# A change to a kernel

A Trainium2 kernel in raw Bass for eight cores. Each change is traced through the code before it is run; then its result is given, and at the end why.

## The inputs

From the reference program:

~~~python
kernel_name = 'mk_adaln_d1_jaxref_1024_7e81a6'
def setup_inputs(seed: int = 0):
    np.random.seed(seed)
    _w = jnp.asarray
    def _L0_attn_setup():
        import jax, jax.numpy as jnp
        import numpy as np
        K_HEADS = 16
        key = jax.random.key(seed)
        k1, k2 = jax.random.split(key)
        z = jax.random.normal(k1, (2, 2048, 1024), dtype=jnp.float32)
        W_qkv = jax.random.normal(k2, (3072, 1024), dtype=jnp.float32) * (1.0 / np.sqrt(1024))
        return {'z': z, 'W_qkv': W_qkv}
    _L0_attn_in = _L0_attn_setup()
    def _L0_ffn_setup():
        import jax, jax.numpy as jnp
        import numpy as np
        HIDDEN = 1024
        INNER = 4096
        def _weight_quant(w):
            scale = 1.0 / jnp.clip(jnp.mean(jnp.abs(w)), 1e-05)
            wq = jnp.clip(jnp.round(w * scale), -1.0, 1.0) / scale
            return w + jax.lax.stop_gradient(wq - w)
        def _act_quant(x):
            scale = 127.0 / jnp.clip(jnp.max(jnp.abs(x), axis=-1, keepdims=True), 1e-05)
            xq = jnp.clip(jnp.round(x * scale), -128.0, 127.0) / scale
            return x + jax.lax.stop_gradient(xq - x)
        def _bitlinear(x, w):
            return jnp.einsum('bsi,oi->bso', _act_quant(x), _weight_quant(w))
        key = jax.random.key(seed)
        k0, k1, k2, k3 = jax.random.split(key, 4)
        x = jax.random.normal(k0, (4, 2048, HIDDEN), dtype=jnp.float32)
        w_gate = jax.random.normal(k1, (INNER, HIDDEN), dtype=jnp.float32) / np.sqrt(HIDDEN)
        w_up = jax.random.normal(k2, (INNER, HIDDEN), dtype=jnp.float32) / np.sqrt(HIDDEN)
        w_down = jax.random.normal(k3, (HIDDEN, INNER), dtype=jnp.float32) / np.sqrt(INNER)
        return {'x': x, 'w_gate': w_gate, 'w_up': w_up, 'w_down': w_down}
    _L0_ffn_in = _L0_ffn_setup()
    _L0_c = _w((lambda *s: np.random.randn(*s).astype(np.float32) * 0.05)(8, 1024))
    _L0_wmod = _w((lambda *s: np.random.randn(*s).astype(np.float32) * 0.05)(1024, 6 * 1024) * (1024 ** -0.5))
    _d = {
        "L0_attn_z": _L0_attn_in["z"],
        "L0_attn_W_qkv": _L0_attn_in["W_qkv"],
        "L0_ffn_w_gate": _L0_ffn_in["w_gate"],
        "L0_ffn_w_up": _L0_ffn_in["w_up"],
        "L0_ffn_w_down": _L0_ffn_in["w_down"],
        "L0_c": _L0_c,
        "L0_wmod": _L0_wmod,
    }
    _x0 = _d["L0_attn_z"]
    _d["L0_attn_z"] = jax.random.normal(jax.random.fold_in(jax.random.key(seed), 1), (8, 2048, 1024), dtype=_x0.dtype)
    del _x0
    return _d
~~~

## The kernel

This version passes the check below. Parts that the changes do not touch are left out, as marked.

~~~python
import numpy as np
import concourse.bass as bass
import concourse.mybir as mybir
from collections import deque
from concourse.bass_utils import run_bass_kernel_spmd
F32 = mybir.dt.float32
BF16 = mybir.dt.bfloat16
I32 = mybir.dt.int32
FP8 = mybir.dt.float8e4
AF = mybir.ActivationFunctionType
ALU = mybir.AluOpType
AX = mybir.AxisListType.X
D, T, NH, DH, NI = 1024, 2048, 16, 64, 4096
NP = NH // 2
NDB = D // 128
RND = 1.5 * 2.0 ** 23
EPS = 1e-5
ROOT = float(127 << 22)
TOP = 320.0
NPT = 8
class Lane:
    def __init__(self, nc, eng, name):
        self.e = eng
        self.sem = nc.alloc_semaphore("done_" + name)
        self.n = 0
        self.seen = {}
    def did(self, ins):
        ins.then_inc(self.sem, 1)
        self.n += 1
        return (self.sem, self.n)
    def need(self, *toks):
        for tok in toks:
            if tok is None:
                continue
            sem, val = tok
            if self.seen.get(id(sem), 0) < val:
                self.e.wait_ge(sem, val)
                self.seen[id(sem)] = val
class Flow:
    def __init__(self, nc, name):
        self.sem = nc.alloc_semaphore("dma_" + name)
        self.n = 0
    def go(self, lane, out, in_, **kw):
        lane.e.dma_start(out=out, in_=in_, **kw).then_inc(self.sem, 16)
        self.n += 16
        return (self.sem, self.n)
    def tok(self):
        return (self.sem, self.n) if self.n else None
def build_nc():
    nc = bass.Bass("TRN2", target_bir_lowering=False)
    PE, V = Lane(nc, nc.tensor, "pe"), Lane(nc, nc.vector, "dve")
    S, G = Lane(nc, nc.scalar, "act"), Lane(nc, nc.gpsimd, "pool")
    Y = Lane(nc, nc.sync, "sp")
    def din(name, shape, dt=F32):
        return nc.dram_tensor(name, shape, dt, kind="ExternalInput").ap()
# ... lines 56 to 58 left out
    wmod_d = din("wmodT", [6 * D, D])
    wqk_d = din("wqk", [NP * 128, 2048])
    wv_d = din("wv", [4 * 128, 2048])
    wg_d = din("wg", [128, 32768])
# ... lines 63 to 69 left out
    x2_d = nc.dram_tensor("x2d", [4 * NP * 128, 512], F32, kind="Internal").ap()
    td_d = nc.dram_tensor("td", [128, 32768], FP8, kind="Internal").ap()
    out_d = nc.dram_tensor("outT", [D, T], F32, kind="ExternalOutput").ap()
    base = -(-nc.sbuf_base // 32) * 32
    KB = 1024
    def at(name, kb, shape, dt):
        return nc.alloc_sbuf_tensor_at(name, shape, dt, offset=base + int(kb * KB))[:]
# ... lines 77 to 80 left out
    cst = at("cst_s", 1.5, [128, 4], F32)
    modv = at("modv", 1.53125, [128, 48], F32)
    avec = at("avec", 1.71875, [128, 8], F32)
    bvec = at("bvec", 1.75, [128, 8], F32)
    gav = at("gav", 1.78125, [128, 8], F32)
    gbv = at("gbv", 1.8125, [128, 8], F32)
# ... lines 87 to 112 left out
    PT = [at("PT%d" % i, o + 2 * i, [128, 1024], BF16) for i in range(NPT)]
# ... lines 114 to 153 left out
    psS = nc.alloc_psum_tensor("psS", [128, 2048], F32)[:]
    psV = nc.alloc_psum_tensor("psV", [128, 1024], F32)[:]
    psA, psD = psV[:, 0:512], psV[:, 512:1024]
    psP = nc.alloc_psum_tensor("psP", [128, 1024], F32)[:]
    def bankS(i):
        return psS[:, i * 512:(i + 1) * 512]
    def bankP(i):
        return psP[:, i * 512:(i + 1) * 512]
# ... lines 162 to 175 left out
    def mod_load(k):
        b = k % 6
        Y.need(wm_free[b])
        wm_tok[k] = f_wm[b].go(Y, wm[b], wmod_d[k * 128:(k + 1) * 128, :])
    mj = {"t": None}
    def mod_dot(k):
        b = k % 6
        V.need(wm_tok[k], t_silc, mj["t"])
        t = V.did(V.e.scalar_tensor_tensor(mjunk, wm[b], 1.0, cB, ALU.mult, ALU.mult,
                                           accum_out=modv[:, k:k + 1]))
        mj["t"] = wm_free[b] = modt[k] = t
    def gate_vec(dst, col):
        src = modv[:, col:col + 8]
        tq, uq = gtmp[:, 0:8], gtmp[:, 8:16]
        V.need(modt[col + 7], gate_vec_t[0])
        a = V.did(V.e.tensor_scalar(tq, src, 0.25, None, ALU.max))
        b = V.did(V.e.tensor_scalar(uq, src, -0.25, None, ALU.min))
        c_ = V.did(V.e.tensor_scalar(dst, src, 0.0, None, ALU.is_ge))
        V.need(b)
        d_ = V.did(V.e.tensor_sub(tq, tq, uq))
        V.need(d_)
        e_ = V.did(V.e.tensor_mul(dst, dst, tq))
        V.need(e_)
        gate_vec_t[0] = V.did(V.e.tensor_add(dst, dst, uq))
        return gate_vec_t[0]
    gate_vec_t = [None]
    p_free = [None, None]
    p_next = [0]
    p_one = [False]
    def take_bank(b=None):
        if b is None:
            b = 1 if p_one[0] else p_next[0] % 2
            p_next[0] += 1
        PE.need(p_free[b])
        return b
    jobs = deque()
    job_state = {"cur": None, "due": 0.0}
    def job(n, needs, mm, after, cost):
        jobs.append((n, needs, mm, after))
        job_state["due"] += cost
    def run_jobs(budget):
        used = 0.0
        while used < budget:
            if job_state["cur"] is None:
                if not jobs:
                    return used
                n, needs, mm, after = jobs.popleft()
                needs()
                job_state["cur"] = [n, 0, mm, after, take_bank()]
            cur = job_state["cur"]
            ins, cost = cur[2](cur[1], bankP(cur[4]))
            cur[1] += 1
            used += cost
            job_state["due"] -= cost
            if cur[1] == cur[0]:
                tok = PE.did(ins)
                p_free[cur[4]] = cur[3](bankP(cur[4]), tok)
                job_state["cur"] = None
        return used
    f_wqk = [Flow(nc, "wqk%d" % i) for i in range(2)]
    f_wv = Flow(nc, "wv")
    wqk_tok, wv_tok = {}, {}
    wqk_free, wv_free = [None, None], [None]
    def load_wqk(c):
        G.need(wqk_free[c % 2])
        wqk_tok[c] = f_wqk[c % 2].go(G, wqk[c % 2], wqk_d[c * 128:(c + 1) * 128, :])
    def load_wv(p):
        G.need(wv_free[0])
        wv_tok[p] = f_wv.go(G, wv, wv_d[p * 128:(p + 1) * 128, :])
    exp_tok, s_tok, av_tok = {}, {}, {}
    k_tok, q_tok, v_tok = {}, {}, {}
    sq_free = [None, None]
    sq_n = [0]
    km_tok = {}
    def half(hd):
        return slice(64 * hd, 64 * hd + 64)
    def job_qk(c, w, n):
        wt = wqk[c % 2]
        if w:
            dst = [Kz[c % 2][h][half(h), n * 512:(n + 1) * 512] for h in range(2)]
            reader = s_tok.get((c - 2) * 64 + 63)
        else:
            dst = [Qz[(4 * c + n) % 3][h][half(h), :] for h in range(2)]
            reader = s_tok.get((4 * c + n - 3) * 16 + 15)
        sb = sq_n[0] % 2
        sq_n[0] += 1
        st = {}
        def needs():
            PE.need(wqk_tok[c])
        def mm(i, bank):
            return PE.e.matmul(bank, wt[:, (w * 8 + i) * 128:(w * 8 + i + 1) * 128],
                               hA[:, i * T + n * 512:i * T + (n + 1) * 512],
                               start=(i == 0), stop=(i == 7)), 1.0
        def after(bank, tok):
            wqk_free[c % 2] = tok
            S.need(tok, sq_free[sb])
            st["sq"] = S.did(S.e.activation(sqn[sb], bank, AF.Square))
            V.need(st["sq"], reader, ones_tok)
            V.did(V.e.tensor_copy(dst[0], bank[half(0), :]))
            t = V.did(V.e.tensor_copy(dst[1], bank[half(1), :]))
            if w:
                k_tok[(c, n)] = t
            return t
        job(8, needs, mm, after, 8.0)
        def needs_n():
            PE.need(st["sq"])
        def mm_n(i, bank):
            return PE.e.matmul(bank, bswap, sqn[sb], start=True, stop=True), 1.0
        def after_n(bank, tok):
            sq_free[sb] = tok
            V.need(tok)
            if w:
                t = V.did(V.e.reduce_max(nkm[:, n:n + 1], bank, axis=AX))
                if n == 3:
                    V.need(t)
                    a = V.did(V.e.reduce_max(nkm[:, 4:5], nkm[:, 0:4], axis=AX))
                    V.need(a)
                    a = V.did(V.e.tensor_scalar(nkm[:, 5:6].bitcast(I32),
                                                nkm[:, 4:5].bitcast(I32), 0.5, ROOT,
                                                ALU.mult, ALU.add))
                    V.need(a)
                    km_tok[c] = V.did(V.e.tensor_scalar(nkm[:, 6 + c % 2:7 + c % 2], nkm[:, 5:6],
                                                        -1.0, None, ALU.mult))
                return t
            t = V.did(V.e.tensor_scalar(yrt.bitcast(I32), bank.bitcast(I32), 0.5, ROOT,
                                        ALU.mult, ALU.add))
            V.need(t, km_tok[c])
            col = nkm[:, 6 + c % 2:7 + c % 2]
            qz = Qz[(4 * c + n) % 3]
            V.did(V.e.tensor_scalar(qz[0][64:65, :], yrt[64:65, :], col[64:65, :], TOP,
                                    ALU.mult, ALU.add))
            q_tok[(c, n)] = V.did(V.e.tensor_scalar(qz[1][0:1, :], yrt[0:1, :], col[0:1, :], TOP,
                                                    ALU.mult, ALU.add))
            return t
        return lambda: job(1, needs_n, mm_n, after_n, 1.0)
    def job_v(p, u):
        def needs():
            PE.need(wv_tok[p])
        def mm(i, bank):
            k, db = i // 8, i % 8
            kt = 2 * u + k
            return PE.e.matmul(bank[:, k * 256:(k + 1) * 256],
                               hA[:, db * T + kt * 128:db * T + (kt + 1) * 128],
                               wv[:, db * 256:(db + 1) * 256],
                               start=(db == 0), stop=(db == 7)), 0.5
        def after(bank, tok):
            wv_free[0] = tok
            for j in range(2):
                c = 2 * p + j
                V.need(tok, av_tok.get((c - 3) * 64 + 63), ones_tok)
                dst = Vt[c % 3][:, u * 512:(u + 1) * 512].rearrange(
                    "p (k h e) -> p k h e", k=2, h=2)[:, :, :, 0:64]
                src = bank.rearrange("p (k j h e) -> p k j h e", k=2, j=2, h=2)[:, :, j, :, :]
                t = V.did(V.e.tensor_copy(dst, src))
                v_tok[(c, u)] = t
            return t
        job(16, needs, mm, after, 8.0)
    for i in range(3):
        G.did(G.e.memset(Vt[i], 1.0))
    for i in range(3):
        for h in range(2):
            G.did(G.e.memset(Qz[i][h], 0.0))
    for i in range(2):
        for h in range(2):
            ones_tok = G.did(G.e.memset(Kz[i][h], 0.0))
            G.need(ones_tok)
            row = 64 * (1 - h)
# ... lines 343 to 349 left out
    def x_load(t):
        Y.need(x_free[t % 8])
        x_tok[t] = f_x[t % 8].go(Y, xin[t % 8], x_d[t * 128:(t + 1) * 128, :])
# ... lines 353 to 359 left out
    def stats(n):
# ... lines 361 to 369 left out
        mu4 = bass.AP(bnm.tensor, 0, [[8, 128], [2, 4]])
        sd = S.did(S.e.activation(rstd[:, 0:4], var4, AF.Sqrt, bias=cst[:, 0:1]))
        V.need(sd, norm_t.get(n - 1))
        rs = V.did(V.e.reciprocal(rstd[:, 4:8], rstd[:, 0:4]))
        V.need(rs)
        bns_t[0] = stat_t[n] = V.did(V.e.scalar_tensor_tensor(
            rstd[:, 8:12], mu4, -1.0, rstd[:, 4:8], ALU.mult, ALU.mult))
    def normalize(n):
        S.need(stat_t[n])
        for i in range(4):
            xs = xin[(n * 4 + i) % 8]
            norm_t[n] = S.did(S.e.activation(xs, xs, AF.Identity, scale=rstd[:, 4 + i:5 + i],
                                             bias=rstd[:, 8 + i:9 + i]))
    def turn(n):
        PE.need(norm_t[n])
        last = [None, None]
        for db in range(8):
# ... lines 387 to 394 left out
            if db % 2 or db == 4:
                S.need(tp, t_avec)
                bankS_free[b] = last[0] = S.did(S.e.activation(
                    dst, bankS(b), AF.Identity, scale=avec[:, db:db + 1], bias=modv[:, db:db + 1]))
            else:
                V.need(tp, t_avec)
                bankS_free[b] = last[1] = V.did(V.e.tensor_scalar(
                    dst, bankS(b), avec[:, db:db + 1], modv[:, db:db + 1], ALU.mult, ALU.add))
        for i in range(4):
            x_free[(n * 4 + i) % 8] = tp
# ... lines 405 to 411 left out
    def project(n):
        norm_k = job_qk(0, 1, n)
        job_v(0, 2 * n)
        norm_k()
        norm_q = job_qk(0, 0, 0) if n == 3 else None
        job_v(0, 2 * n + 1)
        if norm_q:
            norm_q()
        run_jobs(1e9)
# ... lines 421 to 432 left out
    V.need(modt[15])
    t_avec = V.did(V.e.tensor_scalar(avec, modv[:, 8:16], 1.0, None, ALU.add))
    turn(0)
    for n in range(4):
# ... lines 437 to 450 left out
    def piece_mean(m, k):
        src = (wg_d, wu_d, wd_d)[m]
        st = {}
        def load():
            b = st["b"] = st_n[0] % 4
            st_n[0] += 1
            Y.need(st_free[b])
            st["t"] = f_st[b].go(Y, stg[b], src[:, k * 1024:(k + 1) * 1024])
        def red():
            b = st["b"]
            V.need(st["t"])
            st_free[b] = mean_tok[m] = V.did(V.e.reduce_sum(
                macc[:, m * 32 + k:m * 32 + k + 1], stg[b], axis=AX, apply_absolute_value=True))
        return load, [red]
    def piece_tern(m, k):
        src = (wg_d, wu_d, wd_d)[m]
        st = {}
        def load():
            b = st["b"] = st_n[0] % 4
            st_n[0] += 1
            Y.need(st_free[b])
            st["t"] = f_st[b].go(Y, stg[b], src[:, k * 1024:(k + 1) * 1024])
        def p1():
            b = st["b"]
            G.need(st["t"], scale_tok[m])
            t = G.did(G.e.tensor_scalar(stg[b], stg[b], mstat[:, 4 * m + 1:4 * m + 2], RND,
                                        ALU.mult, ALU.add))
            G.need(t)
            st["p1"] = G.did(G.e.tensor_scalar(stg[b], stg[b], RND + 1.0, RND - 1.0,
                                               ALU.min, ALU.max))
        def p2():
            b = st["b"]
            if m < 2:
                dst = (tg, tu)[m][:, k * 1024:(k + 1) * 1024]
            else:
                dst = tdo[k % 2]
                V.need(f_td[k % 2].tok())
            V.need(st["p1"])
            if m == 0:
                V.need(x_free[7])
            t = V.did(V.e.tensor_scalar(dst, stg[b], -RND, None, ALU.add, saturate=False))
            st_free[b] = tern_tok[(m, k)] = t
            if m == 2:
                Y.need(t)
                f_td[k % 2].go(Y, td_d[:, k * 1024:(k + 1) * 1024], tdo[k % 2])
        return load, [p1, p2]
    scale_tok = [None, None, None]
    def job_scale(m):
        ms = mstat[:, 4 * m:4 * m + 4]
        def needs():
            V.need(mean_tok[m])
            t = V.did(V.e.reduce_sum(ms[:, 2:3], macc[:, m * 32:(m + 1) * 32], axis=AX))
            PE.need(t)
        def mm(i, bank):
            return PE.e.matmul(bank[:, 0:1], onesf, ms[:, 2:3], start=True, stop=True), 0.5
        def after(bank, tok):
            V.need(tok)
            t = V.did(V.e.tensor_scalar(ms[:, 0:1], bank[:, 0:1], 1.0 / (NI * D), 1e-5,
                                        ALU.mult, ALU.max))
            V.need(t)
            scale_tok[m] = V.did(V.e.reciprocal(ms[:, 1:2], ms[:, 0:1]))
            return t
        jobs.appendleft((1, needs, mm, after))
        job_state["due"] += 0.5
    def piece_mod(k):
        return (lambda: mod_load(k)), [lambda: mod_dot(k)]
    def vec_b():
        V.need(modt[39])
        vb_tok[0] = V.did(V.e.tensor_scalar(bvec, modv[:, 32:40], 1.0, None, ALU.add))
    vb_tok = [None]
    gv_tok = {}
    for m in range(2):
        for k in range(32):
            bg.append(piece_mean(m, k))
    bg.append((lambda: None, [lambda: job_scale(0)]))
    for k in range(24, 48):
        bg.append(piece_mod(k))
    bg.append((lambda: job_scale(1), [vec_b]))
    for m in range(2):
        for k in range(32):
            bg.append(piece_tern(m, k))
    for k in range(32):
        bg.append(piece_mean(2, k))
    bg.append((lambda: None, [lambda: job_scale(2)]))
    for k in range(32):
        bg.append(piece_tern(2, k))
    later = deque()
    def bg_tick(step, start=None):
        for _ in range(len(later)):
            when, part = later.popleft()
            if when <= step:
                part()
            else:
                later.append((when, part))
        if start and bg:
            load, parts = bg.popleft()
            load()
            for i, part in enumerate(parts):
                later.append((step + start + 3 * i, part))
# ... lines 550 to 556 left out
    def load_xr(g):
        c, q = g // 4, g % 4
        b = g % 2
        Y.need(f_x2[b].tok())
        xr_tok[g] = f_xr[b].go(Y, xr[b], xT_d[c * 128:(c + 1) * 128, q * 512:(q + 1) * 512])
    def emit_scores(s):
        g, kt = s // 16, s % 16
        c, q = g // 4, g % 4
        b = s % 2
        PE.need(s_free[b], k_tok[(c, kt // 4)], q_tok[(c, q)])
        for hd in range(2):
            ins = PE.e.matmul(bankS(2 * b + hd), Kz[c % 2][hd][:, kt * 128:(kt + 1) * 128],
                              Qz[g % 3][hd], start=True, stop=True)
        s_tok[s] = PE.did(ins)
    def emit_exp(s):
        b = s % 2
        S.need(s_tok[s], av_tok.get(s - NPT))
        exp_tok[s] = s_free[b] = S.did(S.e.activation(
            PT[s % NPT], psS[:, b * 1024:(b + 1) * 1024], AF.Exp, scale=0.125))
    def emit_av(s):
        g, kt = s // 16, s % 16
        c = g // 4
        if kt == 0:
            PE.need(av_free[0])
        PE.need(exp_tok[s], v_tok[(c, kt // 2)])
        for hd in range(2):
            vo = (kt * 2 + hd) * 128
            ins = PE.e.matmul((psA, psD)[hd], Vt[c % 3][:, vo:vo + 128],
                              PT[s % NPT][:, hd * 512:(hd + 1) * 512],
                              start=(kt == 0), stop=(kt == 15))
        av_tok[s] = PE.did(ins)
        if kt == 15:
            finish_group(g)
    rest = deque()
    def finish_group(g):
        lo, hi = slice(0, 64), slice(64, 128)
        V.need(av_tok[g * 16 + 15])
        t = V.did(V.e.transpose(Dt[hi, :], psV[hi, :]))
        V.need(t)
        t = V.did(V.e.reciprocal(Dc[hi, :], Dt[hi, :].rearrange("p (j i) -> p j i", i=32)[:, :, 0]))
        V.need(t)
        rest.append(lambda: divide(g, t))
    def divide(g, t):
        lo, hi = slice(0, 64), slice(64, 128)
        t = V.did(V.e.transpose(Dt[hi, :].rearrange("p (j i) -> p j i", i=32),
                                Dc[hi, :].unsqueeze(2).broadcast_to([64, 32, 32])))
        V.need(t)
        V.did(V.e.tensor_tensor(Rt[lo, :], psA[lo, :], Dt[hi, 0:512], ALU.mult))
        t = V.did(V.e.tensor_tensor(Rt[hi, :], psD[lo, :], Dt[hi, 512:1024], ALU.mult))
        av_free[0] = den_free[0] = t
        rest.append(lambda: add_residual(g, t))
    def add_residual(g, t):
        c, q = g // 4, g % 4
        b = g % 2
        V.need(t, xr_tok[g], gv_tok["a"])
        t = V.did(V.e.scalar_tensor_tensor(xr[b], Rt, gav[:, c:c + 1], xr[b], ALU.mult, ALU.add))
        Y.need(t)
        x2_tok[(c, q)] = f_x2[b].go(Y, x2_d[(q * NP + c) * 128:(q * NP + c + 1) * 128, :], xr[b])
        if g + 2 < 32:
            load_xr(g + 2)
    f_x2n = Flow(nc, "x2n")
    hq_tok, hq_free = {}, [None, None]
    al_tok = {}
    ln = {"x2n_free": None, "lb": [None, None], "lq": [None, None], "lam": None, "dg1": None}
    al_free = [None, None]
    def bc3(ap2, rep):
        return ap2.unsqueeze(1).broadcast_to([128, rep, ap2.shape[1]])
    def norm2_stages(g):
        q, off = g // 2, (g % 2) * 256
        st = {}
        x3 = x2n.rearrange("p (c t) -> p c t", c=8)
        def load():
            for c in range(NP):
                Y.need(x2_tok[(c, q)])
            Y.need(ln["x2n_free"], wqk_free[0], wqk_free[1])
            src = bass.AP(x2_d.tensor, q * NP * 128 * 512 + off,
                          [[512, 128], [128 * 512, NP], [1, 256]])
            st["x"] = f_x2n.go(Y, x3, src)
        def cast(j):
            def f():
                b = j % 2
                S.need(st["x"], ln["lb"][b], ln["lq"][b])
                S.e.activation(lb[b], x2n[:, j * 512:(j + 1) * 512], AF.Copy)
                st["c%d" % j] = S.did(S.e.activation(lq[b], x2n[:, j * 512:(j + 1) * 512],
                                                     AF.Square))
            return f
        def stat(j):
            def f():
                b = j % 2
                if j == 0:
                    st["b"] = take_bank(0)
                bank = bankP(st["b"])
                PE.need(st["c%d" % j])
                for k in range(2):
                    PE.e.matmul(bank[:, 0:256], onesb, lb[b][:, k * 256:(k + 1) * 256],
                                start=(j == 0 and k == 0), stop=False)
                for k in range(2):
                    ins = PE.e.matmul(bank[:, 256:512], onesb, lq[b][:, k * 256:(k + 1) * 256],
                                      start=False, stop=(j == 3 and k == 1))
                ln["lb"][b] = ln["lq"][b] = st["mm"] = PE.did(ins)
            return f
        def var():
            bank = bankP(st["b"])
            V.need(st["mm"])
            t = V.did(V.e.tensor_scalar(lmu, bank[:, 0:256], 1.0 / D, None, ALU.mult))
            V.need(t)
            t = V.did(V.e.tensor_mul(lrs, lmu, lmu))
            V.need(t)
            t = V.did(V.e.scalar_tensor_tensor(lvr, bank[:, 256:512], 1.0 / D, lrs,
                                               ALU.mult, ALU.subtract))
            p_free[st["b"]] = t
            S.need(t)
            st["sd"] = S.did(S.e.activation(lvr, lvr, AF.Sqrt, bias=cst[:, 0:1]))
        def apply1():
            V.need(st["sd"])
            t = V.did(V.e.reciprocal(lrs, lvr))
            V.need(t)
            st["r"] = V.did(V.e.tensor_mul(lmu, lmu, lrs))
        def affine(j):
            def f():
                xp = x3[:, 2 * j:2 * j + 2, :]
                V.need(st["r"])
                t = V.did(V.e.tensor_tensor(xp, xp, bc3(lrs, 2), ALU.mult))
                V.need(t)
                t = V.did(V.e.tensor_tensor(xp, xp, bc3(lmu, 2), ALU.subtract))
                S.need(t, vb_tok[0])
                for c in (2 * j, 2 * j + 1):
                    sl = x2n[:, c * 256:(c + 1) * 256]
                    t = S.did(S.e.activation(sl, sl, AF.Identity, scale=bvec[:, c:c + 1],
                                             bias=modv[:, 24 + c:25 + c]))
                st["h%d" % j] = t
            return f
        def absmax(j):
            def f():
                S.need(st["h%d" % j])
                if j > 1:
                    S.need(st["am"])
                t = S.did(S.e.activation(la[j and 1], x2n[:, j * 512:(j + 1) * 512], AF.Abs))
                if j == 0:
                    return
                V.need(t, st.get("am"))
                st["am"] = V.did(V.e.tensor_max(la[0], la[0], la[1]))
                if j == 3:
                    V.need(st["am"], ln["lam"])
                    st["am"] = V.did(V.e.tensor_max(lam, la[0][:, 0:256], la[0][:, 256:512]))
                    ln["lb"] = [st["am"], st["am"]]
                    ln["lq"] = [st["am"], st["am"]]
            return f
        def maxT():
            b = st["b2"] = take_bank(0)
            PE.need(st["am"])
            for k in range(2):
                ins = PE.e.transpose(bankP(b)[:, k * 128:(k + 1) * 128],
                                     lam[:, k * 128:(k + 1) * 128], ident)
            ln["lam"] = tp = PE.did(ins)
            mm1 = m1[:, 2 * g:2 * g + 2]
            V.need(tp)
            t = V.did(V.e.reduce_max(mm1, bankP(b)[:, 0:256].rearrange("p (k t) -> p k t", k=2),
                                     axis=AX))
            p_free[b] = t
            V.need(t)
            t = V.did(V.e.tensor_scalar(mm1, mm1, EPS, None, ALU.max))
            V.need(t)
            t = V.did(V.e.reciprocal(sc1[:, 0:2], mm1))
            V.need(t)
            t = V.did(V.e.tensor_scalar(sc1[:, 0:2], sc1[:, 0:2], 127.0, None, ALU.mult))
            V.need(scale_tok[0])
            t = V.did(V.e.tensor_scalar(sc1[:, 2:4], mm1, mstat[:, 0:1], 1.0 / 127.0,
                                        ALU.mult, ALU.mult))
            V.need(t, ln["dg1"])
            for k in range(4):
                t = V.did(V.e.tensor_scalar(dg1[:, k * 128:(k + 1) * 128], ident,
                                            sc1[:, k:k + 1], None, ALU.mult))
            st["dg"] = t
        def spread():
            b = st["b3"] = take_bank(0)
            PE.need(st["dg"])
            for k in range(4):
                ins = PE.e.matmul(bankP(b)[:, k * 128:(k + 1) * 128], onesf,
                                  dg1[:, k * 128:(k + 1) * 128], start=True, stop=True)
            ln["dg1"] = t = PE.did(ins)
            V.need(t, al_free[g % 2])
            al_tok[g] = V.did(V.e.tensor_copy(alB[g % 2], bankP(b)[:, 256:512]))
            st["sp"] = t
        def scale(j):
            def f():
                b = st["b3"]
                xp = x3[:, 2 * j:2 * j + 2, :]
                V.need(st["sp"])
                t = V.did(V.e.tensor_tensor(xp, xp, bc3(bankP(b)[:, 0:256], 2), ALU.mult))
                if j == 3:
                    p_free[b] = t
                V.need(t, hq_free[g % 2])
                t = V.did(V.e.tensor_scalar(
                    hq[g % 2][:, j * 512:(j + 1) * 512], x2n[:, j * 512:(j + 1) * 512],
                    RND, RND, ALU.add, ALU.subtract))
                if j == 3:
                    hq_tok[g] = ln["x2n_free"] = t
            return f
        return [load, lambda: None, cast(0), cast(1),
                lambda: (stat(0)(), cast(2)()), lambda: (stat(1)(), cast(3)()),
                stat(2), stat(3), var, apply1] + [affine(j) for j in range(4)] + [
                    absmax(j) for j in range(4)] + [lambda: None, maxT, lambda: None, spread] + [
                    scale(j) for j in range(4)]
    gv = {"done": False}
    load_xr(0)
    load_xr(1)
    for k in range(16, 24):
        mod_dot(k)
        if k < 18:
            mod_load(k + 6)
    gv_tok["a"] = gate_vec(gav, 16)
    def queue_group(c, q):
        todo = [(c, 0, q + 1)] if q < 3 else []
        if c + 1 < NP:
            todo += [(c + 1, 1, n) for n in ((0,), (1,), (2, 3), ())[q]]
            todo += [(c + 1, 0, 0)] if q == 3 else []
        more = [((c + 1) // 2, 2 * q + u) for u in range(2)] if c % 2 and c + 1 < NP else []
        norm = None
        for t in todo:
            nxt = job_qk(*t)
            if norm:
                norm()
            norm = nxt
        for i, t in enumerate(more):
            job_v(*t)
            if norm and i == 0:
                norm()
                norm = None
        if norm:
            norm()
    LAST = 32 * 16
    av_due = deque(range(LAST))
    def due(s):
        return (s // 16) * 16 + 5.5 + 0.76 * (s % 16)
    side = deque()
    step = 0
    while av_due:
        s = step
        if s < LAST:
            g, kt = s // 16, s % 16
            c, q = g // 4, g % 4
            if kt == 0:
                run_jobs(1e9)
                queue_group(c, q)
                if q == 3 and c + 2 < NP:
                    load_wqk(c + 2)
                if q == 0 and c % 2 == 0 and c + 2 < NP:
                    load_wv((c + 2) // 2)
            emit_scores(s)
            emit_exp(s)
        while av_due and due(av_due[0]) <= s and av_due[0] <= s - 2:
            emit_av(av_due.popleft())
        if s < LAST:
            run_jobs(job_state["due"] / max(1, 15 - kt))
        if rest:
            rest.popleft()()
        if s >= 31 * 16:
            if not side and (0 not in hq_tok) and not gv["done"]:
                gv["done"] = True
                p_one[0] = True
                side.extend(norm2_stages(0))
            if side:
                side.popleft()()
        bg_tick(s, 7 if (s % 16) in (0, 3, 5, 8, 11, 13) else None)
        step += 1
    while rest:
        rest.popleft()()
    while side:
        side.popleft()()
    for _ in range(30):
        bg_tick(step)
        step += 1
    run_jobs(1e9)
    gv_tok["b"] = gate_vec(gbv, 40)
    f_dt = [Flow(nc, "dt%d" % i) for i in range(4)]
    f_xo = [Flow(nc, "xo%d" % i) for i in range(3)]
    f_out = [Flow(nc, "out%d" % i) for i in range(3)]
    dt_tok, xo_tok = {}, {}
    dt_free = [None] * 4
    g_free, u_free = [None, None], [None, None]
    sg_free = [None, None, None]
    gup_tok = {}
    mab_tok = {}
    gq_tok = {}
    gq_free = [None, None]
    gm_tok, gm_free = {}, [None, None]
    ff = {"s2": None, "s2free": None, "vq": [None, None], "mab_free": None, "dg2": None,
          "mab1": None}
    att_end = [av_tok[LAST - 1], exp_tok[LAST - 1], st_free]
    def run_side(n):
        for _ in range(n):
            if side:
                side.popleft()()
    def emit_A(g, hook):
        gb = gup[g % 2]
        PE.need(hq_tok[g])
        if g == 0:
            PE.need(exp_tok[LAST - 1], exp_tok[LAST - 2])
            V.need(f_x2[0].tok(), f_x2[1].tok())
        def second(i):
            b = i % 2
            V.need(st_a[i][1], st_a[i][0])
            if i == 0:
                V.need(gq_free[g % 2])
            gs = gb[:, i * 512:(i + 1) * 512]
            t = V.did(V.e.tensor_tensor(gs, sg[i % 3], bankS(2 + b), ALU.mult))
            u_free[b] = t
            gup_tok[(g, i)] = t
            S.need(t)
            st_b[i] = S.did(S.e.activation(sg[i % 3], gs, AF.Abs))
        def third(i):
            V.need(st_b[i])
            if i == 0:
                V.need(ff["mab_free"])
                t = V.did(V.e.tensor_copy(mab, sg[i % 3]))
            else:
                V.need(mab_tok[g])
                t = V.did(V.e.tensor_max(mab, mab, sg[i % 3]))
            sg_free[i % 3] = mab_tok[g] = t
        st_b = {}
        st_a = {}
        for i in range(16):
# ... lines 880 to 900 left out
            ty = V.did(V.e.tensor_tensor(
                sg[i % 3].rearrange("p (o t) -> p o t", o=2),
                bankS(b).rearrange("p (o t) -> p o t", o=2), bc3(alB[g % 2], 2), ALU.mult))
            g_free[b] = al_free[g % 2] = ty
            S.need(ty)
# ... lines 906 to 914 left out
    def quant_stages(g):
        gb, gqb = gup[g % 2], gq[g % 2]
        st = {}
        def comb():
            V.need(mab_tok[g], ff["mab1"])
            st["m"] = ff["mab_free"] = V.did(V.e.tensor_max(mab1, mab[:, 0:256], mab[:, 256:512]))
        def maxT():
            b = take_bank(1)
            PE.need(st["m"])
            for k in range(2):
                ins = PE.e.transpose(bankP(b)[:, k * 128:(k + 1) * 128],
                                     mab1[:, k * 128:(k + 1) * 128], ident)
            ff["mab1"] = tp = PE.did(ins)
            V.need(tp)
            m2, s2, gm = sc2[:, 0:2], sc2[:, 2:4], sc2[:, 4:6]
            t = V.did(V.e.reduce_max(m2, bankP(b)[:, 0:256].rearrange("p (k t) -> p k t", k=2),
                                     axis=AX))
            p_free[b] = t
            V.need(t)
            t = V.did(V.e.tensor_scalar(m2, m2, EPS, None, ALU.max))
            V.need(t)
            t = V.did(V.e.reciprocal(s2, m2))
            V.need(t)
            t = V.did(V.e.tensor_scalar(s2, s2, 127.0, None, ALU.mult))
            a = V.did(V.e.tensor_mul(gm, m2, m1[:, 2 * g:2 * g + 2]))
            V.need(a, scale_tok[1], scale_tok[2])
            a = V.did(V.e.tensor_scalar(gm, gm, mstat[:, 4:5], mstat[:, 8:9], ALU.mult, ALU.mult))
            V.need(a)
            a = V.did(V.e.tensor_scalar(gm, gm, 1.0 / (127.0 * 127.0), None, ALU.mult))
            V.need(a, ff["dg2"])
            for k in range(4):
                t = V.did(V.e.tensor_scalar(dg2[:, k * 128:(k + 1) * 128], ident,
                                            sc2[:, 2 + k:3 + k], None, ALU.mult))
            st["dg"] = t
        def spread():
            b = take_bank(1)
            PE.need(st["dg"])
            for k in range(4):
                ins = PE.e.matmul(bankP(b)[:, k * 128:(k + 1) * 128], onesf,
                                  dg2[:, k * 128:(k + 1) * 128], start=True, stop=True)
            ff["dg2"] = t = PE.did(ins)
            V.need(t, gm_free[g % 2])
            st["s2"] = V.did(V.e.tensor_copy(s2B, bankP(b)[:, 0:256]))
            p_free[b] = gm_tok[g] = V.did(V.e.tensor_copy(gmB[g % 2], bankP(b)[:, 256:512]))
        def quant(i):
            def f():
                b = i % 2
                V.need(st["s2"], ff["vq"][b])
                t = V.did(V.e.tensor_tensor(
                    vq[b].rearrange("p (o t) -> p o t", o=2),
                    gb[:, i * 512:(i + 1) * 512].rearrange("p (o t) -> p o t", o=2),
                    bc3(s2B, 2), ALU.mult))
                S.need(t)
                t = S.did(S.e.activation(vq[b], vq[b], AF.Identity, bias=cst[:, 1:2]))
                S.need(t)
                ff["vq"][b] = gq_tok[(g, i)] = S.did(S.e.activation(
                    gqb[:, i * 1024:i * 1024 + 512], vq[b], AF.Identity, bias=cst[:, 2:3]))
            return f
        return [comb, lambda: None, maxT, lambda: None, spread] + [quant(i) for i in range(16)]
    c_n = [0]
    cp = {"store": None, "ot": [None, None]}
    def c_loads(g, dp):
        n = c_n[0]
        c_n[0] += 1
        q, off = g // 2, (g % 2) * 256
        for k in range(2):
            d = 2 * dp + k
            b = (2 * n + k) % 4
            Y.need(dt_free[b])
            if n == 0:
                Y.need(f_td[0].tok(), f_td[1].tok(), *st_free)
            dt_tok[(g, d)] = (f_dt[b].go(Y, dt8[b], td_d[:, d * 4096:(d + 1) * 4096]), b)
        b = n % 3
        Y.need(f_out[b].tok())
        src = bass.AP(x2_d.tensor, (q * NP + 2 * dp) * 128 * 512 + off,
                      [[512, 128], [128 * 512, 2], [1, 256]])
        xo_tok[(g, dp)] = (f_xo[b].go(Y, xo[b].rearrange("p (k t) -> p k t", k=2), src), b)
    def emit_C(g, hook, nxt):
        gqb = gq[g % 2]
        for dp in range(4):
# ... lines 995 to 1000 left out
            for k in range(2):
                d = 2 * dp + k
                tok, wb = dt_tok[(g, d)]
                PE.need(tok)
                for oc in range(32):
                    if k == 0 and oc % 2 == 0:
                        PE.need(gq_tok[(g, oc // 2)])
                    ins = PE.e.matmul(bank[:, k * 256:(k + 1) * 256],
                                      dt8[wb][:, oc * 128:(oc + 1) * 128],
                                      gqb[:, (oc // 2) * 1024 + (oc % 2) * 256:
                                          (oc // 2) * 1024 + (oc % 2) * 256 + 256],
                                      start=(oc == 0), stop=(oc == 31))
                    if oc == 15:
                        hook(None)
                dt_free[wb] = tC = PE.did(ins)
                hook(None)
            V.need(tC, gm_tok[g], gv_tok["b"], cp["ot"][b])
            for k in range(2):
                d = 2 * dp + k
                t = V.did(V.e.scalar_tensor_tensor(
                    ot[b][:, k * 256:(k + 1) * 256], bank[:, k * 256:(k + 1) * 256],
                    gbv[:, d:d + 1], gmB[g % 2], ALU.mult, ALU.mult))
            (av_free, den_free)[b][0] = gm_free[g % 2] = t
            tok, xb = xo_tok[(g, dp)]
            G.need(t, tok)
            t = G.did(G.e.tensor_tensor(xo[xb], xo[xb], ot[b], ALU.add))
            cp["ot"][b] = t
            def store(t=t, xb=xb, dp=dp):
                Y.need(t)
                dst = bass.AP(out_d.tensor, 2 * dp * 128 * T + g * 256,
                              [[T, 128], [128 * T, 2], [1, 256]])
                f_out[xb].go(Y, dst, xo[xb].rearrange("p (k t) -> p k t", k=2))
            cp["store"] = store
        gq_free[g % 2] = tC
    def hook_A(i):
        run_side(2)
        if bg or later:
            bg_tick(step + 6 * hook_n[0], 5 if bg else None)
            run_jobs(1e9)
            hook_n[0] += 1
    hook_n = [0]
    def drain_side():
        while side:
            side.popleft()()
    def mixed(a, b):
        a, b = deque(a), deque(b)
        while a or b:
            if a:
                side.append(a.popleft())
            if b:
                side.append(b.popleft())
    def next_loads(g):
        def nxt(dp):
            if dp < 3:
                c_loads(g, dp + 1)
            elif g < 7:
                c_loads(g + 1, 0)
        return nxt
    mixed(norm2_stages(1), [])
    emit_A(0, hook_A)
    drain_side()
    mixed(quant_stages(0), norm2_stages(2))
    emit_A(1, hook_A)
    while bg or later:
        hook_A(0)
    c_loads(0, 0)
    for g in range(1, 8):
        drain_side()
        mixed(quant_stages(g), norm2_stages(g + 2) if g + 2 < 8 else [])
        emit_C(g - 1, lambda _: run_side(1), next_loads(g - 1))
        if g < 7:
            emit_A(g + 1, hook_A)
    drain_side()
    emit_C(7, lambda _: None, next_loads(7))
    cp["store"]()
    for b in range(3):
        Y.need(f_out[b].tok())
    blk.__exit__(None, None, None)
    return nc
_cache = {}
def kernel(L0_attn_z, L0_attn_W_qkv, L0_ffn_w_gate, L0_ffn_w_up, L0_ffn_w_down,
           L0_c, L0_wmod):
    import ml_dtypes
    f32 = np.float32
    z = np.asarray(L0_attn_z, f32)
    B = z.shape[0]
    ac = np.ascontiguousarray
    W = np.asarray(L0_attn_W_qkv, f32).reshape(NP, 2, 3, DH, NDB, 128)
    W = W.transpose(2, 0, 5, 4, 1, 3).reshape(3, NP, 128, NDB, 128)
    wqk = ac(np.stack([W[0], W[1]], axis=2).reshape(NP * 128, 2048))
    wv = ac(W[2].reshape(4, 2, 128, NDB, 128).transpose(0, 2, 3, 1, 4).reshape(4 * 128, 2048))
    def ffn_in(w):
        return ac(np.asarray(w, f32).reshape(32, 128, NDB, 128).transpose(3, 0, 2, 1)
                  .reshape(128, 32768))
    wd = ac(np.asarray(L0_ffn_w_down, f32).reshape(NDB, 128, 32, 128).transpose(3, 0, 2, 1)
            .reshape(128, 32768))
    bd = np.zeros((128, 128), ml_dtypes.bfloat16)
    bd[:64, 64:] = 1
    bd[64:, :64] = 1
    shared = {
        "wmodT": ac(np.asarray(L0_wmod, f32).T), "wqk": wqk, "wv": wv,
        "wg": ffn_in(L0_ffn_w_gate), "wu": ffn_in(L0_ffn_w_up), "wd": wd,
        "identf": np.eye(128, dtype=f32), "onesf": np.ones((128, 128), f32),
        "onesb": np.ones((128, 128), ml_dtypes.bfloat16), "bswap": bd,
        "cst": np.tile(np.array([[EPS, RND, -RND, 0.0]], f32), (128, 1)),
    }
    if "nc" not in _cache:
        _cache["nc"] = build_nc()
    nc = _cache["nc"]
    in_maps = []
    for b in range(B):
        m = dict(shared)
        m["x"] = ac(z[b])
        m["xT"] = ac(z[b].T)
        m["c"] = ac(np.asarray(L0_c[b], f32).reshape(1, D))
# ... lines 1116 to 1120 left out
~~~

## The check

Each version is built for the chip and then run in the instruction-level simulator with its race detector on. The run must end, and the outputs must be finite and agree with the reference within bounds. A version can fail by a data race, a semaphore race, a deadlock, NaN or inf, wrong values, a read of memory that it has not written, or a refusal by the build. The simulator fills memory that was never written with NaN and refuses most reads of bytes that still belong to an earlier tile.

## Change 1, to the kernel above

~~~diff
--- before.py
+++ after.py
@@ -283,7 +283,7 @@
             return PE.e.matmul(bank, bswap, sqn[sb], start=True, stop=True), 1.0
         def after_n(bank, tok):
             sq_free[sb] = tok
-            V.need(tok)
+            V.need(tok, *list(q_tok.values())[-1:])
             if w:
                 t = V.did(V.e.reduce_max(nkm[:, n:n + 1], bank, axis=AX))
                 if n == 3:
@@ -621,7 +621,7 @@
     al_free = [None, None]
     def bc3(ap2, rep):
         return ap2.unsqueeze(1).broadcast_to([128, rep, ap2.shape[1]])
-    def norm2_stages(g):
+    def norm2_stages(g, wide=False):
         q, off = g // 2, (g % 2) * 256
         st = {}
         x3 = x2n.rearrange("p (c t) -> p c t", c=8)
@@ -679,11 +679,11 @@
                 t = V.did(V.e.tensor_tensor(xp, xp, bc3(lrs, 2), ALU.mult))
                 V.need(t)
                 t = V.did(V.e.tensor_tensor(xp, xp, bc3(lmu, 2), ALU.subtract))
-                S.need(t, vb_tok[0])
+                V.need(t, vb_tok[0])
                 for c in (2 * j, 2 * j + 1):
                     sl = x2n[:, c * 256:(c + 1) * 256]
-                    t = S.did(S.e.activation(sl, sl, AF.Identity, scale=bvec[:, c:c + 1],
-                                             bias=modv[:, 24 + c:25 + c]))
+                    t = V.did(V.e.tensor_scalar(sl, sl, bvec[:, c:c + 1], modv[:, 24 + c:25 + c],
+                                                ALU.mult, ALU.add))
                 st["h%d" % j] = t
             return f
         def absmax(j):
@@ -753,11 +753,15 @@
                 if j == 3:
                     hq_tok[g] = ln["x2n_free"] = t
             return f
-        return [load, lambda: None, cast(0), cast(1),
-                lambda: (stat(0)(), cast(2)()), lambda: (stat(1)(), cast(3)()),
-                stat(2), stat(3), var, apply1] + [affine(j) for j in range(4)] + [
-                    absmax(j) for j in range(4)] + [lambda: None, maxT, lambda: None, spread] + [
-                    scale(j) for j in range(4)]
+        def both(*fs):
+            return lambda: [f() for f in fs]
+        wait = lambda: None
+        few = [wait] if wide else []
+        return ([load, wait, wait] + 3 * few + [cast(0), cast(1)] + few + [
+                both(stat(0), cast(2)), both(stat(1), cast(3))] + few + [stat(2), stat(3)] + few + [
+                var, apply1, both(affine(0), affine(1)), both(affine(2), affine(3)),
+                both(absmax(0), absmax(1)), both(absmax(2), absmax(3)), wait, maxT, wait, spread] +
+                [scale(j) for j in range(4)])
     gv = {"done": False}
     load_xr(0)
     load_xr(1)
@@ -768,7 +772,9 @@
     gv_tok["a"] = gate_vec(gav, 16)
     def queue_group(c, q):
         todo = [(c, 0, q + 1)] if q < 3 else []
-        if c + 1 < NP:
+        if c + 1 == NP:
+            todo = [(c, 0, n) for n in ((1, 2), (3,), (), ())[q]]
+        else:
             todo += [(c + 1, 1, n) for n in ((0,), (1,), (2, 3), ())[q]]
             todo += [(c + 1, 0, 0)] if q == 3 else []
         more = [((c + 1) // 2, 2 * q + u) for u in range(2)] if c % 2 and c + 1 < NP else []
@@ -811,14 +817,14 @@
             run_jobs(job_state["due"] / max(1, 15 - kt))
         if rest:
             rest.popleft()()
-        if s >= 31 * 16:
+        if s >= 30 * 16:
             if not side and (0 not in hq_tok) and not gv["done"]:
                 gv["done"] = True
                 p_one[0] = True
-                side.extend(norm2_stages(0))
+                side.extend(norm2_stages(0, True))
             if side:
                 side.popleft()()
-        bg_tick(s, 7 if (s % 16) in (0, 3, 5, 8, 11, 13) else None)
+        bg_tick(s, 7 if (s % 16) in ((0, 3, 5, 8, 11, 13) if s < 480 else (0, 5, 11)) else None)
         step += 1
     while rest:
         rest.popleft()()
@@ -1056,7 +1062,7 @@
             elif g < 7:
                 c_loads(g + 1, 0)
         return nxt
-    mixed(norm2_stages(1), [])
+    side.extend(norm2_stages(1, True))
     emit_A(0, hook_A)
     drain_side()
     mixed(quant_stages(0), norm2_stages(2))
~~~

### Trace

1. The hunks, in order.
- `after_n`: adds a V wait on the newest entry of `q_tok`. It touches `yrt`, `nkm` and `Qz`.
- `norm2_stages(g, wide)`: new flag.
- `affine`: the last step moves from S to V as `tensor_scalar` on slices of `x2n`, with scalars `bvec` and `modv`.
- Stage list: pairs of stages merge, and `wide` adds idle stages.
- `queue_group`: for c = 7 the Q jobs become (1,2), (3), none, none.
- Main loop: `norm2_stages(0, True)` starts at step 480 instead of 496, and `p_one` with it. Background starts from step 480 are at 0, 5, 11.
- `norm2_stages(1, True)` goes straight into `side`.

2. Can the new wait in `after_n` hang? `list(q_tok.values())[-1:]` is empty before the first Q job, and afterwards is a V token. Its increment comes from an instruction already ahead on V, so it can be met. It makes the two reads of `yrt` (into `qz[0]` and `qz[1]`) finish before the next write of `yrt`. The token belongs to the second read; V has one semaphore, so reaching that count means that the first has also completed.

3. Does issuing two Q jobs together at g=28 overwrite a live `Qz`? Job n=1 takes slot 29%3=2 with reader `s_tok` of 26*16+15=431. Job n=2 takes slot 30%3=0 with reader 27*16+15=447. `queue_group` runs at step 448 before `emit_scores(448)`, so both tokens exist when `.get` is called. Group 28 reads slot 1. At g=29 job n=3 takes slot 1 with reader 28*16+15=463, present at step 464. No reader is None by mistake.

4. Are the tokens there when the scores ask? Q(7,0) and K(7,n) come from c=6, which takes the `else` branch as before. Q(7,1) and Q(7,2) are drained by `run_jobs(1e9)` at step 464, and Q(7,3) at 480. Groups 29, 30 and 31 index `q_tok` after that. The job order is q1, q2, n1, n2; `sqn` has two slots and `sq_n` alternates, so q2 does not touch the slot n1 reads. A third job waits on `sq_free`.

5. Step 480: does the load meet data that is not yet stored or a buffer in use? It needs `x2_tok[(c, 0)]` for c up to 7, that is group 28. due(463)=448+5.5+11.4=464.9, so `emit_av(463)` is at step 465; `divide` and `add_residual` follow within a few steps, well before 480. Its store is on `f_x2[0]`, and `load_xr(30)` right behind it waits for `f_x2[0].tok()` before the group 30 store can exist. The wait on 15*16=240 therefore cannot be filled by a later DMA, which the Trainium skill's DMA page warns of for two in flight on one semaphore.

6. The load also waits on `wqk_free[0]` and `wqk_free[1]`. Had a Q job of c=7 still been unissued, the saved token would be too old. The last reader of `wqk[1]` is job (7,0,3), issued in group 29 and drained at the head of step 480, before the side code. The token is the final one. The same PE token follows the last reads of `hA`; the last V jobs are issued in groups 20 to 23. `load_wqk` ends with c=7. The address lines are left out, so which buffers share bytes with `lb`, `lq`, `la`, `dg1` or `hq` is not seen; the printed waits name only `wqk`.

7. PSUM banks: can a job hold `bankP(0)` while the norm takes it? At step 480 `cur` is None and `jobs` is empty after the drain. `p_one` is then set, so later jobs (`job_scale(2)`) take bank 1. `take_bank(0)` makes PE wait on `p_free[0]`, the V token of the last reader. Within the norm, `var` frees the bank, `maxT` takes and frees it, `spread` takes it until `scale(3)`. Different banks do not collide.

8. Stage order after merging. `both(stat(0), cast(2))` runs `stat(0)` first, which sets `ln["lb"][0]` for the cast. `absmax(0)` writes `la[0]`, `absmax(1)` writes `la[1]` and V takes the max after the S token. `absmax(2)` waits on `st["am"]`, and `absmax(3)` waits on the newer one. The wide list has 29 stages, steps 480 to 508, one per step; every wait names a token already issued, so no cycle arises.

9. `affine` on V: multiply, wait, subtract, wait (t and `vb_tok[0]`), then `tensor_scalar` in place. Operands are SBUF fp32, [128,256] with two [128,1] fp32 scalars, which is legal. `vb_tok[0]` follows `V.need(modt[39])`, and on the one V count this covers `modv` columns 24 to 31 and `bvec`. It is issued from background entry 89, long before. `st["h%d"]` is now a V token; `absmax` does `S.need` on it. S no longer waits inside `affine`; does `la` lose its guard against the stat matmuls? V waited on `st["mm"]` in `var`, so S reaches that through `st["h0"]`.

10. Does S still finish reading `x2n` before `scale` rewrites it? `absmax(3)` makes V wait on the last Abs token, which covers the earlier ones by count. The rounding changes from a fused multiply-add on ScalarE to two ALU stages, which moves results only slightly.

11. Background count: 64+1+24+1+64+32+1+32=219 entries. Starts: 30 groups by 6 = 180, two groups by 3 = 6, plus one at step 512, since due(511)=512.9 keeps the loop to step 513. That is 187, entries 0 to 186. Entry 185 is the last mean of m=2: started at 507, reduced at 514. Entry 186 is `job_scale(2)`: started at 512, run at 519. Both fall in the 30 closing ticks (514 to 543), and `run_jobs(1e9)` follows. So `scale_tok[2]` is set before `piece_tern(2, 0)` and before `quant_stages(0)`, where a None would have skipped the wait.

12. The 32 remaining ternary pieces start from `hook_A`. How often `emit_A` calls it is left out, but `while bg or later: hook_A(0)` drains them before `c_loads(0, 0)`, which reads the final `f_td` tokens and `st_free`.

13. Later norms: 23 stages beside 21 quant stages, emptied by `drain_side`. Norm g+2 writes `hq[g % 2]` and `alB[g % 2]` after `emit_A(g)` has been issued; the `al_free` line is printed, the `hq_free` one is left out. The order of emission there is unchanged.

14. Weighing: no printed line gives a race, a missing token or an illegal operand. The riskiest access is the `x2n` load at step 480, closed by `Y.need(ln["x2n_free"], wqk_free[0], wqk_free[1])` together with the moved Q jobs. The remaining risk lies in the unseen address map. The forecast is that the version passes.

Verdict before the run: it passes the check (chance of passing: 88 in 100).

### Result

The version passed the check.

## Why change 1 passed

A near version failed with a data race:

~~~text
RaceCondition: Single-core race (core 0)
WRITE(yrt_116) without proper synchronization with prior op READ(yrt_116) which is DVE instruction #778, but this WRITE is only synchronized with DVE instructions through #777.
Prior Instruction I-7254 : DVE TensorScalarPtr out=[dt.bfloat16@Qz20_93_set+32768:[[512, 1], [1, 512]]] in=[dt.float32@yrt_116_set+32768:[[512, 1], [1, 512]], dt.float32@nkm_59_set+1031:[[16, 1], [1, 1]], 320] op0=AluOpType.mult reverse0=False op1=AluOpType.add reverse1=False apply_transpose=False is_tensor_scalar_addr=False is_scalar_tensor_tensor=False is_tensor_tensor_scan=False negate_second_output=False  update:S[done_dve]++1
[cut]
~~~

From that version to this one:

~~~diff
--- before.py
+++ after.py
@@ -284,5 +284,5 @@
         def after_n(bank, tok):
             sq_free[sb] = tok
-            V.need(tok)
+            V.need(tok, *list(q_tok.values())[-1:])
             if w:
                 t = V.did(V.e.reduce_max(nkm[:, n:n + 1], bank, axis=AX))
~~~

The place most easily broken is `yrt`. For c = 7, q = 0, `queue_group` now lists `(1, 2)`, so the job order is q1, q2, n1, n2 and two Q norms run back to back. The first writes `yrt` and waits for that write through `V.need(t, km_tok[c])`. It then issues the reads into `qz[0]` and `qz[1]`, with no V wait behind them. The second norm writes `yrt` again.

The line that keeps this right is `V.need(tok, *list(q_tok.values())[-1:])`. It waits for the newer read, and by the V count for the one before it.

The near version had only `V.need(tok)`. Its message names the pair: a write of `yrt` against DVE #778, a read of `yrt` into `Qz20`, with synchronization only through #777. The count fits: #777 is likely the earlier `yrt` write. `Qz20` fits slot 29 % 3 = 2, which is group (7, 1); that this is the group is likely, since slot 2 recurs.

In the kernel before the change a group queued at most one Q job. Between two Q norms stood other V waits on later V tokens, such as `V.need(t)` in `finish_group`. The rule is that the checker wants a completion wait or an explicit drain even between two DVE instructions when the later one writes bytes that the earlier one reads, as in the message. What a chip does with this write after read was not run.

The trace in hindsight. The forecast was right. Step 2 decided it: it says the added token makes both reads of `yrt` finish before the next write. Step 4 gave the order q1, q2, n1, n2, but the trace did not join the two or say that the adjacency makes the wait necessary; step 14 named the `x2n` load as riskiest instead.



Steps 6, 9, 12 and 13 touched left-out lines: the address map, the hook calls in `emit_A`, the `hq_free` line. The result settles for the simulator that the `x2n` load at step 480 and the buffers around it do not race.

To carry over. When a change queues two jobs of one kind back to back, check every single-buffered scratch tile they share, here `yrt`, for a wait on the last read before the next write, also when both sit on the same engine.
